# A change to a kernel

A Trainium2 kernel in Tile for eight cores. Each change is traced through the code before it is run; then its result is given, and at the end why.

## The inputs

From the reference program:

~~~python
kernel_name = 'mk_prb_d2_jaxref_r8_b97779'
~~~

The reference program's inputs, by name, type and shape, before any split over the cores:

~~~text
L0_attn_x: bfloat16 [2, 1024, 256]
L0_attn_Wq: bfloat16 [256, 256]
L0_attn_Wk: bfloat16 [256, 256]
L0_attn_Wv: bfloat16 [256, 256]
L0_attn_Wp: bfloat16 [256, 256]
L0_attn_bp: bfloat16 [256]
L0_ffn_W_fc: bfloat16 [1024, 256]
L0_ffn_W_proj: bfloat16 [256, 1024]
L1_attn_wq_a: bfloat16 [192, 256]
L1_attn_q_a_ln_w: bfloat16 [192]
L1_attn_wq_b: bfloat16 [3072, 192]
L1_attn_wkv_a: bfloat16 [128, 256]
L1_attn_kv_a_ln_w: bfloat16 [64]
L1_attn_wkv_b: bfloat16 [4096, 64]
L1_attn_wo: bfloat16 [256, 2048]
L1_ffn_w1: bfloat16 [704, 256]
L1_ffn_w2: bfloat16 [704, 256]
L1_ffn_w3: bfloat16 [256, 704]
~~~

## The kernel

This version passes the check below.

~~~python
import numpy as np
import ml_dtypes
import concourse.bass as bass
from concourse import mybir, masks
CORES = ("core_a", "core_b", "hbm")
G = [list(range(8))]
L0_SHIFT = 50.0
L1_SHIFT = 0.0
RSUM_LO, RSUM_HI = 1e-35, 1e31
MASKED = -3e38
NEVER = -1e30
QK_SCALE = 192.0 ** -0.5
F32_EPS = 1.1920929e-07
def input_shard_spec():
    return {
        "L0_attn_x": (None, CORES, None),
        "L0_attn_Wp": (None, None),
        "L0_ffn_W_fc": (CORES, None),
        "L0_ffn_W_proj": (None, CORES),
        "L1_attn_wq_a": (CORES, None),
        "L1_attn_wkv_a": (CORES, None),
        "L1_attn_wq_b": (CORES, None),
        "L1_attn_wkv_b": (CORES, None),
        "L1_attn_wo": (None, CORES),
        "L1_ffn_w1": (CORES, None),
        "L1_ffn_w2": (CORES, None),
        "L1_ffn_w3": (CORES, None),
    }
def rope_tables():
    inv = 1.0 / 10000.0 ** (np.arange(0, 64, 2, dtype=np.float32) / 64)
    f = np.arange(1024, dtype=np.float32)[:, None] * inv[None, :]
    emb = np.concatenate([f, f], axis=-1)
    return np.cos(emb), np.sin(emb)
def core_table():
    cos, sin = rope_tables()
    tab = np.zeros((8, 128, 658), np.float32)
    ji = np.arange(128)
    for r in range(8):
        pos = 128 * (ji // 16) + 16 * r + ji % 16
        tab[r, :, 0:128] = np.tile(cos[pos].T, (2, 1))
        tab[r, :, 128:256] = np.tile(sin[pos].T, (2, 1))
        tab[r, :, 256:320] = cos[pos]
        s = sin[pos].copy()
        s[:, :32] *= -1.0
        tab[r, :, 320:384] = s
        key = np.arange(128)
        tab[r, :, 384:400] = ((16 * r + np.arange(16))[None, :] >= key[:, None])
        tab[r, :, 400] = 128 * (ji // 16) + 16 * r
        tab[r, :, 401] = ji % 16
        tab[r, :, 402:530] = NEVER * (key[None, :] < key[:, None])
        tab[r, :, 530:658] = np.eye(128)
    return tab.astype(ml_dtypes.bfloat16)
def perm_table():
    m = np.zeros((64, 128), np.float32)
    for d in range(32):
        m[2 * d, d] = 1.0
        m[2 * d + 1, 32 + d] = 1.0
        m[2 * d + 1, 64 + d] = -1.0
        m[2 * d, 96 + d] = 1.0
    return m.astype(ml_dtypes.bfloat16)
def kernel(tc, ins, outs):
    nc = tc.nc
    dt = mybir.dt.bfloat16
    f32 = mybir.dt.float32
    A = mybir.ActivationFunctionType
    ALU = mybir.AluOpType
    AX = mybir.AxisListType
    out = outs[0]
    V, S, P, T = nc.vector, nc.scalar, nc.gpsimd, nc.tensor
    tab_d = nc.inline_tensor(core_table(), name="core_tab")
    perm_d = nc.inline_tensor(perm_table(), name="perm_tab")
    iota_d = nc.inline_tensor(np.arange(1024, dtype=np.float32), name="iota_tab")
    row_d = nc.inline_tensor((np.arange(128)[:, None] + 128 * np.arange(8)[None, :]).astype(np.float32), name="row_tab")
    with tc.sbuf_pool(name="sb", bufs=1) as sb, tc.sbuf_pool(name="wk", bufs=2) as wk, \
            tc.sbuf_pool(name="pt", bufs=6) as pt, \
            tc.psum_pool(name="psS", bufs=2) as psS, tc.psum_pool(name="psA", bufs=2) as psA, \
            tc.psum_pool(name="psG", bufs=2) as psG, tc.manual_schedule():
        made = {}
        def tile(shape, name, dtype=dt):
            if name not in made:
                made[name] = sb.tile(shape, dtype, name=name)
            return made[name]
        def gps(shape, dtype=f32):
            return psG.tile(shape, dtype, name="g")
        def bcast(dst, src, pattern, kind="repeat", **kw):
            with tc.collective(replica_groups=G, shared_outs=[dst], sems=1) as cc:
                inc = cc.remote_dma_broadcast_einops(dst, src, remote_sem=cc.sems[0], **{kind: pattern}, **kw)
                cc.wait_inc(cc.sems[0], inc, acquire=[dst])
        def load(eng, shape, name, src):
            t = tile(shape, name)
            eng.dma_start(out=t[:], in_=src)
            return t
        wqkv = tile([128, 3, 2, 256], "wqkv")
        def load_w(eng, i, n):
            eng.dma_start(out=wqkv[:, i], in_=ins["L0_attn_" + n].rearrange("(c p) e -> p c e", p=128))
        wqb = ins["L1_attn_wq_b"].rearrange("(h d) r -> d h r", d=192)
        x_own = load(nc.sync, [128, 2, 256], "x_own", ins["L0_attn_x"].rearrange("b p e -> p b e"))
        ident = load(S, [128, 128], "ident", tab_d[0, :, 530:658])
        load_w(S, 0, "Wk")
        load_w(nc.sync, 1, "Wq")
        load_w(nc.sync, 2, "Wv")
        wfp = tile([128, 512], "wfp")
        nc.sync.dma_start(out=wfp[:, 0:256], in_=ins["L0_ffn_W_fc"][:, :])
        nc.sync.dma_start(out=wfp[:, 256:512].rearrange("p (c e) -> p c e", c=2), in_=ins["L0_ffn_W_proj"].rearrange("(c p) e -> p c e", p=128))
        wo = load(nc.sync, [128, 2, 256], "wo", ins["L1_attn_wo"].rearrange("(c p) e -> p c e", p=128))
        wkvb = load(nc.sync, [128, 2, 2, 64], "wkvb", ins["L1_attn_wkv_b"].rearrange("(h k d) c -> d h k c", h=2, d=128))
        wqbn = load(nc.sync, [128, 2, 192], "wqbn", wqb[0:128])
        wqbp = load(nc.sync, [64, 2, 192], "wqbp", wqb[128:192])
        perm = load(nc.sync, [64, 128], "perm", perm_d[:, :])
        qw = load(nc.sync, [96, 2], "qw", ins["L1_attn_q_a_ln_w"].rearrange("(c p) -> p c", p=96))
        wqkva = tile([40, 256], "wqkva")
        nc.sync.dma_start(out=wqkva[0:16], in_=ins["L1_attn_wkv_a"][:, :])
        nc.sync.dma_start(out=wqkva[16:40], in_=ins["L1_attn_wq_a"][:, :])
        tri = load(nc.sync, [128, 128], "tri", tab_d[0, :, 402:530])
        w12 = tile([88, 2, 256], "w12")
        nc.sync.dma_start(out=w12[:, 0], in_=ins["L1_ffn_w1"][:, :])
        nc.sync.dma_start(out=w12[:, 1], in_=ins["L1_ffn_w2"][:, :])
        w3 = load(nc.sync, [32, 704], "w3", ins["L1_ffn_w3"][:, :])
        wp = load(nc.sync, [128, 2, 256], "wp", ins["L0_attn_Wp"].rearrange("(c p) e -> p c e", p=128))
        bp = load(nc.sync, [128, 256], "bp", ins["L0_attn_bp"][:].partition_broadcast(128))
        kvw = load(nc.sync, [128, 64], "kvw", ins["L1_attn_kv_a_ln_w"][:].partition_broadcast(128))
        pid = nc.sync.partition_id()
        tab = load(nc.sync, [128, 402], "tab", tab_d[bass.ds(pid, 1), :, 0:402].rearrange("o p f -> (o p) f"))
        negh = tile([128, 6], "negh", f32)
        P.memset(negh[:], -0.5)
        hot = tile([128, 512], "hot")
        V.memset(hot[:], 0.0)
        ones = tile([128, 128], "ones")
        V.memset(ones[:], 1.0)
        heater = [psA.tile([128, 512], f32, name="acc")]
        quiet = []
        def heat(n, spare=None):
            for _ in range(0 if quiet else n):
                T.matmul(heater[0][:] if spare is None else spare[:, 0], hot[:, 0:128], hot[:], start=True, stop=True)
        heat(5)
        shift0 = tile([128, 1], "shift0", f32)
        V.memset(shift0[:], -L0_SHIFT)
        sh1 = tile([128, 1], "sh1", f32)
        V.memset(sh1[:], -L1_SHIFT)
        warm = tile([128, 1], "warm", f32)
        S.preload_act_table_set("natural_log_exp_and_others")
        vtk = tile([128, 2, 16, 32], "vtk")
        Vt = tile([128, 8, 4, 32], "Vt")
        packD = tile([128, 1024], "packD")
        packC = tile([128, 192], "packC")
        def rsqrt(out_, in_):
            P.tensor_tensor(out_, in_, negh[0:in_.shape[0], 0:in_.shape[1]], ALU.pow)
        def ln_bn(x, nm):
            st = tile([128, 2, 6], nm + "st", f32)
            for b in range(2):
                V.bn_stats(st[:, b], x[:, b])
        def ln_stats(x, nm, begun=False):
            if not begun:
                ln_bn(x, nm)
            st = tile([128, 2, 6], nm + "st", f32)
            mv = tile([128, 2, 2], nm + "mv", f32)
            rs = tile([128, 2], nm + "rs", f32)
            for b in range(2):
                V.bn_aggr(mv[:, b], st[:, b])
            V.tensor_scalar(rs[:], mv[:, :, 1], 1e-5, None, ALU.add)
            rsqrt(rs[:], rs[:])
            return mv, rs
        def ln_apply(x, y, mv, rs):
            for b in range(2):
                V.tensor_scalar(y[:, b], x[:, b], mv[:, b, 0:1], rs[:, b:b + 1], ALU.subtract, ALU.mult)
        def transpose2(y, yT):
            ps = gps([128, 2, 256], dt)
            for kc in range(2):
                for b in range(2):
                    T.transpose(ps[:, kc, 128 * b:128 * b + 128], y[:, b, 128 * kc:128 * kc + 128], ident[:])
            V.tensor_copy(yT[:], ps[:])
        P.memset(vtk[:], 1.0)
        P.memset(packC[:], 0.0)
        kvo = tile([128, 8, 2, 65], "kvo")
        P.memset(kvo[:, :, :, 64:65], 1.0)
        xm = tile([128, 2, 256], "xm")
        bcast(xm[:].rearrange("p b e -> p (b e)"), x_own[:].rearrange("p b e -> p (b e)"), "R (S i) f -> S (R i) f", "rearrange")
        wq = tile([128, 512], "wq")
        packA = tile([128, 512], "packA")
        allA = tile([128, 8, 512], "allA")
        gsum = tile([128, 4], "gsum", f32)
        gall = tile([128, 8, 4], "gall", f32)
        packB = tile([128, 80], "packB")
        allB = tile([128, 8, 2, 40], "allB")
        allD = tile([128, 8, 1024], "allD")
        allC1 = tile([128, 4, 8, 88], "allC1")
        allC2 = tile([128, 8, 6, 32], "allC2")
        wpT = tile([128, 2, 256], "wpT")
        woT = tile([128, 2, 256], "woT")
        xnm = tile([128, 2, 256], "xnm")
        xnmT = tile([128, 2, 256], "xnmT")
        h2 = tile([128, 8, 256], "h2")
        x1 = tile([128, 2, 256], "x1", f32)
        x1b = tile([128, 2, 256], "x1b", f32)
        tsc = tile([128, 8], "tsc", f32)
        tscb = tile([128, 8], "tscb")
        tth = tile([128, 2, 8], "tth")
        tg = tile([128, 3, 512], "tg")
        tgv = tg[:].rearrange("p t (n k) -> p t n k", k=64)
        twv = wfp[:].rearrange("p (n k) -> p n k", k=64)
        tb3 = [128, 8, 64]
        def ternary_scale():
            V.tensor_reduce(tsc[:], twv, axis=AX.X, op=ALU.add, apply_absolute_value=True)
            V.tensor_scalar(tscb[:], tsc[:], 1.0 / 64, None, ALU.mult)
            V.tensor_scalar(tscb[:], tscb[:], 1e-8, None, ALU.max)
            V.tensor_scalar(tth[:, 0], tscb[:], 0.5, None, ALU.mult)
            V.tensor_scalar(tth[:, 1], tscb[:], -0.5, None, ALU.mult)
        def ternary_above():
            V.tensor_tensor(tgv[:, 0], twv, tth[:, 0].unsqueeze(2).to_broadcast(tb3), ALU.is_gt)
        def ternary_join():
            V.tensor_tensor(tgv[:, 1], twv, tth[:, 1].unsqueeze(2).to_broadcast(tb3), ALU.is_lt)
            V.tensor_tensor(tgv[:, 2], tgv[:, 0], tgv[:, 1], ALU.subtract)
            V.tensor_tensor(wq[:].rearrange("p (n k) -> p n k", k=64), tgv[:, 2], tscb[:].unsqueeze(2).to_broadcast(tb3), ALU.mult)
        def transposed(dst, blocks, eng):
            ps = gps([128, 2, 256], dt)
            for kc in range(2):
                for o in range(2):
                    T.transpose(ps[:, kc, 128 * o:128 * o + 128], blocks(kc, o), ident[:])
            if eng is S:
                S.activation(dst, ps[:], A.Copy)
            else:
                V.tensor_copy(dst, ps[:])
        xT0 = tile([128, 2, 256], "xT0")
        transposed(xT0[:], lambda kc, o: x_own[:, o, 128 * kc:128 * kc + 128], V)
        mv0, rs0 = ln_stats(x_own, "ln0")
        heat(1)
        wT = tile([128, 2, 3, 256], "wT")
        def weightT(i):
            transposed(wT[:, :, i], lambda kc, o: wqkv[:, i, o, 128 * kc:128 * kc + 128], S)
        okc = tile([128, 2], "okc", f32)
        onecol = tile([128, 1], "onecol", f32)
        V.memset(onecol[:], 1.0)
        def count_safe(col, sums, tmp):
            V.tensor_scalar(tmp, sums, RSUM_LO, None, ALU.is_ge)
            V.scalar_tensor_tensor(tmp, sums, RSUM_HI, tmp, ALU.is_le, ALU.mult, accum_out=okc[:, col:col + 1])
        weightT(0)
        weightT(1)
        pkq = psS.tile([128, 2, 512], f32, name="S")
        pcs = psS.tile([128, 2, 512], f32, name="S")
        cs = tile([128, 3, 256], "cs")
        for kc in range(2):
            T.matmul(pcs[:, 0], ones[:], wT[:, kc, 0:2], start=(kc == 0), stop=(kc == 1))
        S.activation(cs[:, 0:2], pcs[:, 0].rearrange("p (k o) -> p k o", k=2), A.Copy)
        for b in range(2):
            for kc in range(2):
                T.matmul(pkq[:, b], xT0[:, kc, 128 * b:128 * b + 128], wT[:, kc, 0:2], start=(kc == 0), stop=(kc == 1))
        weightT(2)
        nmr = tile([128, 2], "nmr", f32)
        ternary_scale()
        P.memset(packD[:, 256:1024], 0.0)
        V.scalar_tensor_tensor(nmr[:], mv0[:, :, 0], -1.0, rs0[:], ALU.mult, ALU.mult)
        tb = tile([128, 2, 3, 256], "tb")
        kf = tile([128, 2, 16, 16], "kf", f32)
        ktk = tile([128, 2, 16, 32], "ktk")
        qtk = tile([128, 2, 16, 32], "qtk")
        def j16(ap):
            return ap.rearrange("p (j d) -> p j d", d=16)
        def centred(dst, src, b, i):
            V.scalar_tensor_tensor(dst, j16(src), rs0[:, b:b + 1], j16(tb[:, b, i]), ALU.mult, ALU.add)
        for b in range(2):
            V.tensor_scalar(tb[:, b, 0:2], cs[:, 0:2], nmr[:, b:b + 1], None, ALU.mult)
            centred(kf[:, b], pkq[:, b, 0:256], b, 0)
            S.activation(ktk[:, b, :, 0:16], kf[:, b], A.Copy)
            P.tensor_tensor(ktk[:, b, :, 16:32], kf[:, b], ktk[:, b, :, 0:16], ALU.subtract)
            centred(qtk[:, b, :, 0:16], pkq[:, b, 256:512], b, 1)
            S.activation(qtk[:, b, :, 16:32], qtk[:, b, :, 0:16], A.Copy)
        pv = psA.tile([128, 2, 256], f32, name="acc")
        pcv = gps([128, 256])
        for kc in range(2):
            T.matmul(pcv[:], ones[:], wT[:, kc, 2], start=(kc == 0), stop=(kc == 1))
        S.activation(cs[:, 2], pcv[:], A.Copy)
        for b in range(2):
            for kc in range(2):
                T.matmul(pv[:, b], xT0[:, kc, 128 * b:128 * b + 128], wT[:, kc, 2], start=(kc == 0), stop=(kc == 1))
        QT = tile([128, 1024], "QT")
        KT = tile([128, 1024], "KT")
        VT = tile([128, 1024], "VT")
        def heads(src, dst, j0, j1, copy, wide=False):
            ps = psS.tile([128, 2, 16, 64], dt, name="S")[:, 0] if wide else gps([128, 16, 64], dt)[:]
            for b in range(2):
                for j in range(j0, j1):
                    for hh in range(2):
                        h = 2 * b + hh
                        T.transpose(ps[32 * h:32 * h + 32, j - j0], src[64 * hh:64 * hh + 64, b, j, :],
                                    ident[64 * hh:64 * hh + 64, 64 * hh:64 * hh + 64])
            copy(dst[:].rearrange("p (t j) -> p j t", j=16)[:, j0:j1], ps[:, 0:j1 - j0])
        qwf = tile([96, 2], "qwf", f32)
        P.tensor_copy(qwf[:], qw[:])
        def prep_out():
            transposed(woT[:], lambda hd, oc: wo[:, oc, 128 * hd:128 * hd + 128], S)
            ps = gps([128, 2, 40], dt)
            for k in range(2):
                T.transpose(ps[:, k], wqkva[:, 128 * k:128 * k + 128], ident[0:40, 0:40])
            S.activation(packB[:], ps[:].rearrange("p k m -> p (k m)"), A.Copy)
        def prep_q(ck):
            ps = gps([96, 384])
            for hd in range(2):
                T.matmul(ps[:, 64 - 64 * hd:128 - 64 * hd], wqbn[:, hd, 96 * ck:96 * ck + 96], wkvb[:, hd, 0, :], start=True, stop=True)
            for hd in range(2):
                T.matmul(ps[:, 128:384].rearrange("p (k h c) -> p k h c", k=2, h=2)[:, :, hd, :],
                         wqbp[:, hd, 96 * ck:96 * ck + 96], perm[:].rearrange("p (k c) -> p k c", k=2), start=True, stop=True)
            V.tensor_scalar(packD[0:96, 256 + 384 * ck:256 + 384 * ck + 384], ps[:], qwf[:, ck:ck + 1], None, ALU.mult)
        gather = tc.collective(replica_groups=G, shared_outs=[allB[:], allA[:], allD[:], gall[:]], sems=4)
        cc = gather.__enter__()
        def share(k, dst, src):
            inc = cc.remote_dma_broadcast_einops(dst, src, remote_sem=cc.sems[k], repeat="R p f -> S p R f")
            cc.wait_inc(cc.sems[k], inc, acquire=[dst])
        def bg_share():
            share(2, allA[:], packA[:])
            share(0, allB[:].rearrange("p r k m -> p r (k m)"), packB[:])
        def bg_packA():
            ps = gps([128, 4, 128], dt)
            for k in range(2):
                T.transpose(ps[:, k], wq[:, 128 * k:128 * k + 128], ident[:])
                T.transpose(ps[:, 2 + k], wq[:, 256 + 128 * k:384 + 128 * k], ident[:])
            S.copy(packA[:], ps[:].rearrange("p a b -> p (a b)"))
        ternary_above()
        ternary_join()
        prep_out()
        heads(qtk, QT, 0, 16, S.copy, True)
        heads(ktk, KT, 0, 8, V.tensor_copy, True)
        heads(ktk, KT, 8, 16, V.tensor_copy)
        heat(1)
        bg_packA()
        heat(3)
        bg_share()
        def bg_vtk(b):
            V.tensor_scalar(tb[:, b, 2], cs[:, 2], nmr[:, b:b + 1], None, ALU.mult)
            centred(vtk[:, b, :, 0:16], pv[:, b], b, 2)
        def bg_VT(k):
            heads(vtk, VT, 8 * k, 8 * k + 8, V.tensor_copy)
        def bg_Vt():
            for half in range(2):
                ps = gps([128, 4, 128], dt)
                for k in range(4):
                    T.transpose(ps[:, k], VT[:, 512 * half + 128 * k:512 * half + 128 * k + 128], ident[:])
                V.tensor_copy(Vt[:, 4 * half:4 * half + 4].rearrange("p k h d -> p k (h d)"), ps[:])
        def bg_wcomb():
            ps = gps([128, 256])
            for hd in range(2):
                T.matmul(ps[64 * hd:64 * hd + 64, :], wkvb[:, hd, 1, :], woT[:, hd, :], start=True, stop=True)
            V.tensor_copy(packD[:, 0:256], ps[:])
        w12q = tile([88, 2, 256], "w12q")
        w12g = tile([88, 2, 256], "w12g")
        w3q = tile([32, 704], "w3q")
        w3g = tile([32, 704], "w3g")
        packW = tile([128, 4, 88], "packW")
        gs1 = tile([128, 4], "gs1", f32)
        gth = tile([128, 2, 3], "gth", f32)
        ones32 = tile([128, 128], "ones32", f32)
        fr = tile([128, 2], "fr", f32)
        hold = {}
        def bg_gsum():
            V.memset(gsum[:], 0.0)
            V.memset(ones32[:], 1.0)
            V.tensor_reduce(gsum[0:88, 0:2], w12[:], axis=AX.X, op=ALU.add, apply_absolute_value=True)
            V.tensor_reduce(gsum[0:32, 2:3], w3[:], axis=AX.X, op=ALU.add, apply_absolute_value=True)
        def bg_share2():
            share(3, gall[:], gsum[:])
            share(1, allD[:], packD[:])
            gather.__exit__(None, None, None)
        def bg_wpT():
            transposed(wpT[:], lambda kc, oc: wp[:, oc, 128 * kc:128 * kc + 128], V)
        def bg_gs1():
            V.tensor_reduce(gs1[:], gall[:].rearrange("p r k -> p k r"), axis=AX.X, op=ALU.add)
        def bg_gth():
            ps = gps([128, 4])
            T.matmul(ps[:], ones32[:], gs1[:], start=True, stop=True)
            V.tensor_scalar(gth[:, 0], ps[:, 0:3], 1.0 / (704 * 256), 1e-8, ALU.mult, ALU.add)
            V.tensor_scalar(gth[:, 1], gth[:, 0], -0.5, None, ALU.mult)
            V.tensor_scalar(gth[:, 0], gth[:, 0], 0.5, None, ALU.mult)
        def bg_w12():
            for i in range(2):
                V.tensor_scalar(w12g[:, i], w12[:, i], gth[0:88, 1, i:i + 1], None, ALU.is_lt)
                V.scalar_tensor_tensor(w12q[:, i], w12[:, i], gth[0:88, 0, i:i + 1], w12g[:, i], ALU.is_gt, ALU.subtract)
        def bg_w3():
            V.tensor_scalar(w3g[:], w3[:], gth[0:32, 1, 2:3], 0.5, ALU.is_lt, ALU.mult)
            V.tensor_scalar(w3q[:], w3[:], gth[0:32, 0, 2:3], 0.5, ALU.is_gt, ALU.mult)
            V.tensor_tensor(w3q[:], w3q[:], w3g[:], ALU.subtract)
        def bg_packW():
            ps = gps([128, 352], dt)
            for i in range(2):
                for kc in range(2):
                    T.transpose(ps[:, 176 * i + 88 * kc:176 * i + 88 * kc + 88], w12q[:, i, 128 * kc:128 * kc + 128], ident[0:88, 0:88])
            V.tensor_copy(packW[:].rearrange("p k m -> p (k m)"), ps[:])
        def bg_packC():
            ps = gps([128, 192], dt)
            for k in range(6):
                n = 128 if k < 5 else 64
                T.transpose(ps[0:n, 32 * k:32 * k + 32], w3q[:, 128 * k:128 * k + n], ident[0:32, 0:32])
            V.tensor_copy(packC[:, 0:160], ps[:, 0:160])
            V.tensor_copy(packC[0:64, 160:192], ps[0:64, 160:192])
        def bg_shareC():
            with tc.collective(replica_groups=G, shared_outs=[allC1[:], allC2[:]], sems=1) as cc:
                inc = 0
                for k in range(4):
                    inc += cc.remote_dma_broadcast_einops(allC1[:, k], packW[:, k], remote_sem=cc.sems[0], repeat="R p f -> S p R f")
                inc += cc.remote_dma_broadcast_einops(allC2[:].rearrange("p r k m -> p r (k m)"), packC[:], remote_sem=cc.sems[0], repeat="R p f -> S p R f")
                cc.wait_inc(cc.sems[0], inc, acquire=[allC1[:], allC2[:]])
        def bg_hid(r2):
            ps = gps([128, 2, 256])
            for u in range(2):
                r = 2 * r2 + u
                for kc in range(2):
                    T.matmul(ps[:, u], allA[:, r, 128 * kc:128 * kc + 128], xnmT[:, kc, :], start=(kc == 0), stop=(kc == 1))
            sl = slice(2 * r2, 2 * r2 + 2)
            hr = wk.tile([128, 2, 256], dt, name="hr")
            V.tensor_scalar(hr[:], ps[:], 0.0, None, ALU.max)
            V.tensor_tensor(h2[:, sl], hr[:], hr[:], ALU.mult)
        gj = tile([128, 128], "gj", f32)
        def bg_gram(b):
            ps = gps([128, 128])
            for r in range(8):
                hb = h2[:, r, 128 * b:128 * b + 128]
                T.matmul(ps[:], hb, hb, start=(r == 0), stop=(r == 7))
            V.scalar_tensor_tensor(gj[:], ps[:], 1.0 / 1024, ident[:], ALU.mult, ALU.mult, accum_out=fr[:, b:b + 1])
        def bg_fr():
            V.tensor_scalar(fr[:], fr[:], F32_EPS, None, ALU.add)
            rsqrt(fr[:], fr[:])
        def bg_proj(b, k):
            if k == 0:
                hold[b] = gps([128, 256])
            for r in range(4 * k, 4 * k + 4):
                T.matmul(hold[b][:], h2[:, r, 128 * b:128 * b + 128], allA[:, r, 256:512], start=(r == 0), stop=(r == 7))
        xb = tile([128, 2, 256], "xb", f32)
        def bg_bias():
            P.tensor_tensor(xb[:], xm[:], bp[:].unsqueeze(1).to_broadcast([128, 2, 256]), ALU.add)
        def bg_x1(b):
            V.scalar_tensor_tensor(x1b[:, b], hold[b][:], fr[:, b:b + 1], xb[:, b], ALU.mult, ALU.add)
        ctxS = tile([128, 8, 128], "ctxS")
        steps = [(c, kb) for c in range(2) for kb in range(4 * c + 4)]
        accs = {}
        ptiles = {}
        def scores0(s, hp):
            c, kb = steps[s]
            o = max(0, 128 * kb - 512 * c)
            n = 512 - o
            diag = kb >= 4 * c
            if hp == 0:
                ptiles[s] = pt.tile([128, 4, 512], dt, name="p")
            p = ptiles[s]
            st = psS.tile([128, 2, 512], f32, name="S")
            for u in range(2):
                h = 2 * hp + u
                T.matmul(st[:, u, 0:n], KT[32 * h:32 * h + 32, 128 * kb:128 * kb + 128],
                         QT[32 * h:32 * h + 32, 512 * c + o:512 * c + 512], start=True, stop=not diag)
            if diag:
                for u in range(2):
                    T.matmul(st[:, u, 0:128], ident[:], tri[:], start=False, stop=True)
            S.activation(p[:, 2 * hp:2 * hp + 2, 0:n], st[:, :, 0:n], A.Exp, bias=shift0[:], scale=0.25)
        def values0(s):
            c, kb = steps[s]
            o = max(0, 128 * kb - 512 * c)
            n = 512 - o
            if kb == 0:
                accs[c] = psA.tile([128, 512], f32, name="acc")
            acc = accs[c]
            p = ptiles.pop(s)
            for h in range(4):
                T.matmul(acc[32 * h:32 * h + 32, o:512], Vt[:, kb, h, :], p[:, h, 0:n],
                         start=(kb == 0), stop=(kb == 4 * c + 3))
            if kb == 4 * c + 3:
                (S.copy if c else V.tensor_copy)(ctxS[:, :, 64 * c:64 * c + 64].rearrange("p s (j i) -> p j s i", i=16),
                                                 acc[:].rearrange("p (j s i) -> p j s i", j=4, s=8))
        V_ = values0
        def S_(s, *between):
            scores0(s, 0)
            for f in between:
                f()
            scores0(s, 1)
        S_(0)
        bg_vtk(0)
        bg_vtk(1)
        ln1 = ln_stats(xm, "ln1")
        bg_bias()
        bg_VT(0)
        S_(1, lambda: bg_VT(1))
        ln_apply(xm, xnm, *ln1)
        S_(2, lambda: heat(1), bg_Vt)
        transpose2(xnm, xnmT)
        S_(3, lambda: V_(0))
        prep_q(0)
        V_(1)
        S_(4, lambda: V_(2), lambda: bg_hid(0))
        V_(3)
        bg_hid(1)
        S_(5, lambda: prep_q(1))
        V_(4)
        bg_hid(2)
        S_(6, bg_wcomb)
        bg_hid(3)
        V_(5)
        bg_gsum()
        bg_share2()
        S_(7, lambda: V_(6))
        bg_gram(0)
        S_(8, lambda: bg_gram(1), bg_fr)
        V_(7)
        bg_wpT()
        S_(9, lambda: bg_proj(0, 0))
        V_(8)
        S_(10, lambda: bg_proj(0, 1))
        V_(9)
        S_(11, lambda: bg_x1(0))
        V_(10)
        V_(11)
        bg_proj(1, 0)
        bg_proj(1, 1)
        bg_x1(1)
        bg_gs1()
        def exact_rows(lhsT, rhs, pos, scale, values):
            st = psS.tile([128, 2, 512], f32, name="S")
            for u in range(2):
                T.matmul(st[:, u], lhsT, rhs[u], start=True, stop=True)
            xs = pt.tile([128, 2, 512], f32, name="p")
            xpq = pt.tile([128, 2, 8, 128], dt, name="p")
            xp, xpT = xpq[:, 0], xpq[:, 1]
            mx = tile([128, 1], "mx", f32)
            V.tensor_scalar(xs[:], tile([128, 2, 512], "iota", f32)[:], pos, MASKED, ALU.is_gt, ALU.mult)
            V.tensor_tensor(xs[:], st[:], xs[:], ALU.add)
            V.tensor_reduce(mx[:], xs[:].rearrange("p u k -> p (u k)"), axis=AX.X, op=ALU.max)
            V.tensor_scalar(mx[:], mx[:], -scale, None, ALU.mult)
            S.activation(xp.rearrange("p j k -> p (j k)"), xs[:].rearrange("p u k -> p (u k)"), A.Exp, bias=mx[:], scale=scale)
            ps = gps([128, 8, 128], dt)
            for j in range(8):
                T.transpose(ps[:, j], xp[:, j], ident[:])
            V.tensor_copy(xpT, ps[:])
            ps = gps([128, values[0].shape[-1]])
            for j in range(8):
                T.matmul(ps[:], xpT[:, j], values[j], start=(j == 0), stop=(j == 7))
            return ps
        def exact0():
            nc.sync.dma_start(out=tile([128, 2, 512], "iota", f32)[:].rearrange("p u k -> p (u k)"), in_=iota_d[:].partition_broadcast(128))
            rows = load_f32(row_d)
            xo = tile([128, 4, 32], "xo")
            xr = tile([128, 1], "xr", f32)
            for qb in range(8):
                for h in range(4):
                    hs = slice(32 * h, 32 * h + 32)
                    ps = exact_rows(QT[hs, 128 * qb:128 * qb + 128], [KT[hs, 512 * u:512 * u + 512] for u in range(2)],
                                    rows[:, qb:qb + 1], 0.25, [Vt[:, j, h, :] for j in range(8)])
                    V.reciprocal(xr[:], ps[:, 16:17])
                    V.tensor_scalar(xo[:, h], ps[:], xr[:], None, ALU.mult)
                ps = gps([128, 128], dt)
                T.transpose(ps[:], xo[:].rearrange("p h d -> p (h d)"), ident[:])
                V.tensor_copy(ctxS[:, :, 16 * qb:16 * qb + 16], ps[:].rearrange("p (s i) -> p s i", i=16))
        def load_f32(src):
            t = tile([128, 8], "rows", f32)
            nc.sync.dma_start(out=t[:], in_=src[:, :])
            return t
        p1 = []
        def after_attention(exact):
            ctxR = tile([128, 8, 128], "ctxR")
            bcast(ctxR[:], ctxS[:], "R p S f -> S p R f", "rearrange")
            if not exact:
                for k in range(4):
                    pp = pt.tile([128, 2, 8, 128], dt, name="p")
                    for u in range(2):
                        j = 2 * k + u
                        if j:
                            P.memset(pp[:, u, :, 0:16 * j], 0.0)
                        p1.append(pp[:, u])
            ctx = tile([128, 2, 8, 2, 16], "ctx")
            rc = tile([128, 8, 4], "rc", f32)
            ps = gps([128, 8, 4, 32], dt)
            for k in range(8):
                T.transpose(ps[:, k].rearrange("p h d -> p (h d)"), ctxR[:, k], ident[:])
            V.reciprocal(rc[:], ps[:, :, :, 16])
            for b in range(2):
                V.tensor_tensor(ctx[:, b], ps[:, :, 2 * b:2 * b + 2, 0:16],
                                rc[:, :, 2 * b:2 * b + 2].unsqueeze(3).to_broadcast([128, 8, 2, 16]), ALU.mult)
            heat(3)
            ctxT = tile([128, 2, 2, 128], "ctxT")
            for b in range(2):
                ps = gps([128, 2, 128], dt)
                for kc in range(2):
                    T.transpose(ps[:, kc], ctx[:, b, 4 * kc:4 * kc + 4].rearrange("p r h d -> p (r h d)"), ident[:])
                (V.tensor_copy if b == 0 else S.copy)(ctxT[:, b], ps[:])
            xc = tile([128, 2, 256], "xc")
            st1 = tile([128, 2, 6], "st1", f32)
            mv1 = tile([128, 2, 2], "mv1", f32)
            v16 = tile([128, 3, 2], "v16", f32)
            r16 = tile([128, 3, 2], "r16", f32)
            v1, rs1 = v16[:, 0], r16[:, 0]
            xcT = tile([128, 2, 256], "xcT")
            sx = tile([128, 2], "sx", f32)
            for b in range(2):
                ps = gps([128, 256])
                for kc in range(2):
                    T.matmul(ps[:], ctxT[:, b, kc], wpT[:, kc, :], start=(kc == 0), stop=(kc == 1))
                V.scalar_tensor_tensor(x1[:, b], ps[:], 1.0, x1b[:, b], ALU.mult, ALU.add, accum_out=sx[:, b:b + 1])
                V.tensor_scalar(xc[:, b], x1[:, b], 256.0, sx[:, b:b + 1], ALU.mult, ALU.subtract)
                heat(3)
                ps = gps([128, 2, 128], dt)
                for kc in range(2):
                    T.transpose(ps[:, kc], xc[:, b, 128 * kc:128 * kc + 128], ident[:])
                (S.copy if b == 0 else V.tensor_copy)(xcT[:, :, 128 * b:128 * b + 128], ps[:])
            for b in range(2):
                V.bn_stats(st1[:, b], x1[:, b])
            for b in range(2):
                V.bn_aggr(mv1[:, b], st1[:, b])
            V.tensor_scalar(v1, mv1[:, :, 1], 1e-5, 65536.0, ALU.add, ALU.mult)
            ev1 = tile([128, 2], "ev1", f32)
            V.tensor_scalar(ev1[:], v1, 1e-6, None, ALU.mult)
            heat(2)
            lkv = gps([128, 2, 128])
            lq = psA.tile([128, 2, 192], f32, name="acc")
            for dst, lo, hi in ((lkv, 0, 16), (lq, 16, 40)):
                for b in range(2):
                    for kc in range(2):
                        T.matmul(dst[:, b], xcT[:, kc, 128 * b:128 * b + 128], allB[:, :, kc, lo:hi], start=(kc == 0), stop=(kc == 1))
            heat(8)
            ktok = tile([128, 2, 128], "ktok")
            qn = tile([128, 2, 192], "qn")
            ss = tile([128, 4], "ss", f32)
            rr = r16[:, 1:3].rearrange("p k b -> p (k b)")
            junk = tile([128, 192], "junk")
            for b in range(2):
                S.activation(junk[:, 0:64], lkv[:, b, 0:64], A.Square, scale=0.125, accum_out=ss[:, b:b + 1])
            for b in range(2):
                S.activation(junk[:], lq[:, b], A.Square, scale=192.0 ** -0.5, accum_out=ss[:, 2 + b:3 + b])
            kp = lkv[:, :, 64:128].rearrange("p b (n t) -> p b t n", t=2)
            ka = tile([128, 2, 64], "ka")
            kb_ = tile([128, 2, 64], "kb_")
            kpe = tile([128, 2, 64], "kpe")
            def rope(k, w):
                return tab[:, 256 + 32 * k:256 + 32 * k + 32 * w].rearrange("p (t n) -> p t n", t=w).unsqueeze(1).to_broadcast([128, 2, w, 32])
            V.tensor_tensor(ka[:].rearrange("p b (t n) -> p b t n", t=2), kp, rope(0, 2), ALU.mult)
            for t in range(2):
                V.tensor_tensor(kb_[:, :, 32 * t:32 * t + 32].unsqueeze(2), kp[:, :, 1 - t:2 - t], rope(2 + t, 1), ALU.mult)
            V.tensor_tensor(kpe[:], ka[:], kb_[:], ALU.add)
            S.activation(v16[:, 0], v1, A.Ln)
            for b in range(2):
                S.activation(v16[:, 1:3, b], ss[:].rearrange("p (k b) -> p k b", k=2)[:, :, b], A.Ln, bias=ev1[:, b:b + 1])
            S.activation(r16[:], v16[:], A.Exp, scale=-0.5)
            for b in range(2):
                V.tensor_scalar(ktok[:, b, 0:64], kpe[:, b], rs1[:, b:b + 1], None, ALU.mult)
            for b in range(2):
                V.scalar_tensor_tensor(ktok[:, b, 64:128], lkv[:, b, 0:64], rr[:, b:b + 1], kvw[:], ALU.mult, ALU.mult)
            kTl = tile([128, 2, 128], "kTl")
            ps = gps([128, 2, 128], dt)
            for b in range(2):
                T.transpose(ps[:, b], ktok[:, b], ident[:])
            V.tensor_copy(kTl[:], ps[:])
            kvl = tile([128, 2, 64], "kvl")
            for b in range(2):
                S.activation(qn[:, b], lq[:, b], A.Copy, scale=rr[:, 2 + b:3 + b])
            S.preload_act_table_set("exp_and_others")
            qlT = tile([96, 2, 256], "qlT")
            ps = gps([96, 2, 256], dt)
            for b in range(2):
                for ck in range(2):
                    T.transpose(ps[:, ck, 128 * b:128 * b + 128], qn[:, b, 96 * ck:96 * ck + 96], ident[:])
            V.tensor_copy(qlT[:], ps[:])
            V.tensor_copy(kvl[:], ktok[:, :, 64:128])
            if not exact:
                count_safe(0, rc[:], tile([128, 8, 4], "oks", f32)[:])
            heat(2)
            kTg = tile([128, 8, 2, 128], "kTg")
            kvg = tile([128, 8, 2, 64], "kvg")
            with tc.collective(replica_groups=G, shared_outs=[kTg[:], kvg[:]], sems=2) as cc:
                inc = cc.remote_dma_broadcast_einops(kTg[:].rearrange("p r b t -> p r (b t)"), kTl[:].rearrange("p b t -> p (b t)"),
                                                     remote_sem=cc.sems[0], repeat="R p f -> S p R f")
                cc.wait_inc(cc.sems[0], inc, acquire=[kTg[:]])
                inc = cc.remote_dma_broadcast_einops(kvg[:].rearrange("p j b c -> p j (b c)"), kvl[:].rearrange("p b c -> p (b c)"),
                                                     remote_sem=cc.sems[1], repeat="R (j i) f -> S (R i) j f", sizes={"i": 16})
                cc.wait_inc(cc.sems[1], inc, acquire=[kvg[:]])
            kTA = tile([128, 2, 8, 128], "kTA")
            kTB = tile([128, 2, 8, 128], "kTB")
            def key_blocks(b):
                src = kTg[:, :, b, :].rearrange("p r (j i) -> p j r i", i=16)
                if b == 0:
                    S.copy(kTB[0:64, b].rearrange("p j (r i) -> p j r i", i=16), src[64:128])
                V.tensor_copy(kTA[:, b].rearrange("p j (r i) -> p j r i", i=16), src)
                V.tensor_copy(kTB[64:128, b], kTA[0:64, b])
                if b == 1:
                    V.tensor_copy(kTB[0:64, b], kTA[64:128, b])
                P.tensor_copy(kvo[:, :, b, 0:64], kvg[:, :, b, :])
            qT = tile([128, 2, 2, 8, 128], "qT")
            cossin = tab[:, 0:256].rearrange("p (k t) -> p k t", k=2).unsqueeze(2).to_broadcast([128, 2, 2, 128])
            wqv = allD[0:96, :, 256:1024].rearrange("p r (k m) -> p r k m", k=2)
            def queries(b, c, early=False):
                if early:
                    st = psS.tile([128, 2, 512], f32, name="S")
                    psp = st[:, 0].rearrange("p (k u t) -> p k u t", k=2, u=2)
                    psa = gps([128, 2, 128])[:]
                else:
                    psp = gps([128, 2, 2, 128])[:]
                    psa = gps([128, 2, 128])[:]
                Rs = slice(2 * c, 2 * c + 2)
                for k in range(3):
                    for u in range(2):
                        for ck in range(2):
                            T.matmul(psp[:, k, u] if k < 2 else psa[:, u], wqv[:, 2 * c + u, ck, (128 + 128 * k) % 384:(128 + 128 * k) % 384 + 128],
                                     qlT[:, ck, 128 * b:128 * b + 128], start=(ck == 0), stop=(ck == 1))
                if early:
                    yield
                c12 = wk.tile([128, 2, 2, 128], dt, name="c12")
                V.tensor_tensor(c12[:], psp, cossin, ALU.mult)
                S.activation(qT[0:64, 1, b, Rs, :], psa[0:64], A.Copy)
                S.activation(qT[64:128, 0, b, Rs, :], psa[64:128], A.Copy)
                V.tensor_tensor(qT[0:64, 0, b, Rs, :], c12[0:64, 0], c12[0:64, 1], ALU.add)
                V.tensor_tensor(qT[64:128, 1, b, Rs, :], c12[64:128, 0], c12[64:128, 1], ALU.add)
                yield
            hid = tile([128, 6, 256], "hid")
            def ffn_chunk(k):
                n = 128 if k < 5 else 64
                ps = gps([128, 2, 256])
                for i in range(2):
                    for kc in range(2):
                        T.matmul(ps[0:n, i], allC1[:, 2 * i + kc].rearrange("p r m -> p (r m)")[:, 128 * k:128 * k + n], xlT[:, kc, :],
                                 start=(kc == 0), stop=(kc == 1))
                th = wk.tile([128, 256], f32, name="th")
                S.activation(th[0:n], ps[0:n, 0], A.Tanh, scale=0.5)
                V.scalar_tensor_tensor(hid[0:n, k], th[0:n], 1.0, ps[0:n, 1], ALU.add, ALU.mult)
            def ffn_out(b):
                ps = gps([128, 256])
                for k in range(6):
                    n = 128 if k < 5 else 64
                    T.matmul(ps[:], hid[0:n, k, 128 * b:128 * b + 128], allC2[0:n, :, k, :], start=(k == 0), stop=(k == 5))
                add_out(b, ps)
            xT = tile([128, 8, 2, 128], "xT")
            rcs = tile([128, 4, 2, 4], "rcs", f32)
            ob = tile([128, 2, 256], "ob")
            bad = tile([1, 1], "bad", f32)
            bads = tile([1, 8, 1], "bads", f32)
            anybad = tile([1, 1], "anybad", mybir.dt.int32)
            og = tile([128, 2, 8, 256], "og")
            of = out.rearrange("b (j p) e -> p j b e", p=128)
            parts = [0, 0]
            def add_out(b, ps):
                parts[b] += 1
                if parts[b] < 3:
                    V.tensor_tensor(x1[:, b], ps[:], x1[:, b], ALU.add)
                else:
                    V.tensor_tensor(ob[:, b], ps[:], x1[:, b], ALU.add)
                    with tc.collective(replica_groups=G, shared_outs=[og[:, b], bads[:]], sems=3) as cc:
                        if b == 1 and not exact:
                            inc = cc.remote_dma_broadcast_einops(bads[:], bad[:], remote_sem=cc.sems[2], repeat="R p f -> S p R f")
                            cc.wait_inc(cc.sems[2], inc, acquire=[bads[:]])
                        for k in range(2):
                            half = og[:, b, 4 * k:4 * k + 4]
                            inc = cc.remote_dma_broadcast_einops(half, ob[64 * k:64 * k + 64, b], remote_sem=cc.sems[k],
                                                                 repeat="R (j i) f -> S (R i) j f", sizes={"i": 16})
                            cc.wait_inc(cc.sems[k], inc, acquire=[half])
                    for k in range(2):
                        nc.sync.dma_start(out=of[:, 4 * k:4 * k + 4, b, :], in_=og[:, b, 4 * k:4 * k + 4])
            def attn_out(b, q4):
                ps = gps([128, 256])
                for R in range(4 * q4, 4 * q4 + 4):
                    T.matmul(ps[:], xT[:, R, b, :], allD[:, R, 0:256], start=(R == 4 * q4), stop=(R == 4 * q4 + 3))
                add_out(b, ps)
            def run(g):
                for _ in g:
                    pass
            first = [queries(0, c, True) for c in range(2)]
            for g in first:
                next(g)
            heat(6)
            run(first[0])
            run(first[1])
            key_blocks(0)
            xl = tile([128, 2, 256], "xl")
            xlT = tile([128, 2, 256], "xlT")
            def bg_xl():
                for b in range(2):
                    V.tensor_scalar(xl[:, b], xc[:, b], rs1[:, b:b + 1], None, ALU.mult)
            work = {
                1: [lambda: run(queries(0, 2))], 3: [lambda: run(queries(0, 3))], 4: [bg_xl], 5: [lambda: transpose2(xl, xlT)],
                6: [lambda: run(queries(1, 0))], 8: [lambda: run(queries(1, 1))], 13: [lambda: key_blocks(1), lambda: run(queries(1, 2))],
                15: [lambda: run(queries(1, 3))], 16: [lambda: ffn_chunk(0)], 17: [lambda: ffn_chunk(1)], 18: [lambda: ffn_chunk(2)],
                19: [lambda: ffn_chunk(3)], 22: [lambda: ffn_chunk(4)], 23: [lambda: ffn_chunk(5)], 24: [lambda: ffn_out(0)], 27: [lambda: ffn_out(1)],
            }
            if not exact:
                for s, f in ((2, bg_gth), (2, bg_w12), (4, bg_packW), (7, bg_w3), (9, bg_packC), (9, bg_shareC)):
                    work.setdefault(s, []).append(f)
            m16 = tab[:, 384:400].unsqueeze(1).to_broadcast([128, 8, 16])
            def normalise(b, q4, aa):
                last = b == 1 and q4 == 1
                rc1 = rcs[:, 2 * b + q4]
                xn = wk.tile([128, 4, 2, 64], dt, name="xn")
                for u in range(2):
                    V.reciprocal(rc1[:, u], aa[u][:, :, 64])
                    V.tensor_tensor(xn[:, :, u, :], aa[u][:, :, 0:64], rc1[:, u].unsqueeze(2).to_broadcast([128, 4, 64]), ALU.mult)
                if last:
                    count_safe(1, rcs[:], tile([128, 4, 2, 4], "okt", f32)[:])
                    okn = tile([128, 1], "okn", f32)
                    V.tensor_tensor(okn[:], okc[:, 0:1], okc[:, 1:2], ALU.add)
                    heat(4, psS.tile([128, 2, 512], f32, name="S"))
                yield
                if last:
                    pst = [gps([128, 2, 128], dt) for _ in range(2)]
                    for k in range(4):
                        T.transpose(pst[k // 2][:, k % 2], xn[:, k].rearrange("p u c -> p (u c)"), ident[:])
                    pn = psS.tile([128, 2, 512], f32, name="S")
                    T.matmul(pn[0:1, 0, 0:1], okn[:], onecol[:], start=True, stop=True)
                    V.tensor_copy(xT[:, 4 * q4:4 * q4 + 2, b, :], pst[0][:])
                    S.copy(xT[:, 4 * q4 + 2:4 * q4 + 4, b, :], pst[1][:])
                    V.tensor_scalar(bad[:], pn[0:1, 0, 0:1], 128.0 * 64 - 0.5, None, ALU.is_lt)
                else:
                    ps = gps([128, 4, 128], dt)
                    for k in range(4):
                        T.transpose(ps[:, k], xn[:, k].rearrange("p u c -> p (u c)"), ident[:])
                    V.tensor_copy(xT[:, 4 * q4:4 * q4 + 4, b, :], ps[:])
                yield
                attn_out(b, q4)
                yield
            steps1 = [(b, q4, j) for b in range(2) for q4 in range(2) for j in (0, 7, 1, 6, 2, 5, 3, 4)]
            acc1 = {}
            pend = []
            def scores1(s):
                b, q4, j = steps1[s]
                n = 128 - 16 * j
                st = psS.tile([128, 2, 512], f32, name="S")
                sv = st[:, :, 0:4 * n].rearrange("p u (h q) -> p u h q", q=n)
                for u, kk in enumerate((kTA, kTB)):
                    T.matmul(sv[:, u], kk[:, b, j, :], qT[:, u, b, 4 * q4:4 * q4 + 4, 16 * j:128], start=True, stop=True)
                p = p1[j]
                S.activation(p[:, :, 16 * j:128].rearrange("p (u h) q -> p u h q", u=2), sv, A.Exp, bias=sh1[:], scale=QK_SCALE)
            def mask1(s):
                j = steps1[s][2]
                diag = p1[j][:, :, 16 * j:16 * j + 16]
                V.tensor_tensor(diag, diag, m16, ALU.mult)
            def values1(s):
                b, q4, j = steps1[s]
                if j == 0:
                    acc1[b, q4] = (psA.tile([128, 4, 65], f32, name="acc"), psA.tile([128, 4, 65], f32, name="acc"))
                aa = acc1[b, q4]
                p = p1[j]
                for h in range(8):
                    T.matmul(aa[h // 4][:, h % 4], p[:, h], kvo[:, j, b, :], start=(j == 0 and h % 4 == 0), stop=(j == 4 and h % 4 == 3))
                if j == 4:
                    g = normalise(b, q4, aa)
                    next(g)
                    pend.append(g)
            if exact:
                for s in sorted(work):
                    for f in work[s]:
                        f()
                own = tile([128, 1], "own", f32)
                V.tensor_tensor(own[:], tab[:, 400:401], tab[:, 401:402], ALU.add)
                xo = tile([128, 2, 64], "xo1")
                xr = tile([128, 1], "xr", f32)
                for b in range(2):
                    for R in range(8):
                        for u, kk in enumerate((kTA, kTB)):
                            ps = exact_rows(qT[:, u, b, R, :], [kk[:, b, 4 * v:4 * v + 4, :] for v in range(2)], own[:], QK_SCALE,
                                            [kvo[:, j, b, :] for j in range(8)])
                            V.reciprocal(xr[:], ps[:, 64:65])
                            V.tensor_scalar(xo[:, u], ps[:, 0:64], xr[:], None, ALU.mult)
                        ps = gps([128, 128], dt)
                        T.transpose(ps[:], xo[:].rearrange("p u c -> p (u c)"), ident[:])
                        V.tensor_copy(xT[:, R, b, :], ps[:])
                    attn_out(b, 0)
                    attn_out(b, 1)
                return
            for s in range(35):
                if s >= 3 and (s % 8 != 3 or s == 3):
                    if s % 8 == 4 and s > 4:
                        values1(s - 4)
                    values1(s - 3)
                if s < 32:
                    scores1(s)
                if 1 <= s < 33:
                    mask1(s - 1)
                if pend and s % 8 not in (2, 3) and next(pend[0], 1):
                    pend.pop(0)
                for f in work.get(s, ()):
                    f()
            for g in pend:
                for _ in g:
                    pass
            V.tensor_reduce(anybad[:], bads[:].rearrange("p r k -> p (r k)"), axis=AX.X, op=ALU.max)
            return anybad
        flag = nc.values_load(after_attention(False)[0:1, 0:1], min_val=0, max_val=1)
        with tc.If(flag > 0):
            quiet.append(1)
            exact0()
            after_attention(True)
~~~

## The check

Each version is built for the chip and then run in the instruction-level simulator with its race detector on. The run must end, and the outputs must be finite and agree with the reference within bounds. A version can fail by a data race, a semaphore race, a deadlock, NaN or inf, wrong values, a read of memory that it has not written, or a refusal by the build. The simulator fills memory that was never written with NaN and refuses most reads of bytes that still belong to an earlier tile. Tile gives a tile its slot at its first write; tiles of one tag take their slots in the order in which the code first writes them, while other ready work may be reordered; a deadlock over slots is found when the kernel is built. The race detector takes semaphore waits and drains, with what follows from them, as order. Queue order serves between TensorE's matmuls and transposes, except in the row-tile case below; on another engine it does not order a compute instruction's write after an earlier compute instruction's read, whatever the distance. It also counts as data races, when nothing orders them, two engines on one PSUM bank and 32-partition quadrant, reads included; two matmuls from different row tiles of one tiling mode into one bank and quadrant; and two Pool instructions in which different Q7 cores both read or both write the same 16 partitions, the cores being counted from each operand's start partition. A wait on an engine's compute instruction covers its earlier compute instructions. Most reads of SBUF or PSUM bytes last written under another tensor's name are refused, padding included.

## Change 1, to the kernel above

~~~diff
--- before.py
+++ after.py
@@ -435,19 +435,23 @@
             c, kb = steps[s]
             o = max(0, 128 * kb - 512 * c)
             n = 512 - o
+            w = 2 if n <= 256 else 1
             diag = kb >= 4 * c
             if hp == 0:
                 ptiles[s] = pt.tile([128, 4, 512], dt, name="p")
             p = ptiles[s]
             st = psS.tile([128, 2, 512], f32, name="S")
-            for u in range(2):
-                h = 2 * hp + u
-                T.matmul(st[:, u, 0:n], KT[32 * h:32 * h + 32, 128 * kb:128 * kb + 128],
-                         QT[32 * h:32 * h + 32, 512 * c + o:512 * c + 512], start=True, stop=not diag)
+            sv = st[:, :, 0:w * n].rearrange("p u (k q) -> p u k q", k=w)
+            for k in range(w):
+                for u in range(2):
+                    h = 2 * (hp + k) + u
+                    T.matmul(sv[:, u, k], KT[32 * h:32 * h + 32, 128 * kb:128 * kb + 128],
+                             QT[32 * h:32 * h + 32, 512 * c + o:512 * c + 512], start=(k == 0), stop=not diag)
             if diag:
                 for u in range(2):
-                    T.matmul(st[:, u, 0:128], ident[:], tri[:], start=False, stop=True)
-            S.activation(p[:, 2 * hp:2 * hp + 2, 0:n], st[:, :, 0:n], A.Exp, bias=shift0[:], scale=0.25)
+                    T.matmul(sv[:, u, :, 0:128], ident[:], tri[:].unsqueeze(1).to_broadcast([128, w, 128]), start=False, stop=True)
+            pv_ = p[:, 2 * hp:2 * hp + 2 * w, 0:n].rearrange("p (k u) q -> p u k q", u=2)
+            S.activation(pv_, sv, A.Exp, bias=shift0[:], scale=0.25)
         def values0(s):
             c, kb = steps[s]
             o = max(0, 128 * kb - 512 * c)
@@ -467,7 +471,8 @@
             scores0(s, 0)
             for f in between:
                 f()
-            scores0(s, 1)
+            if s not in (2, 3, 10, 11):
+                scores0(s, 1)
         S_(0)
         bg_vtk(0)
         bg_vtk(1)
@@ -475,38 +480,34 @@
         bg_bias()
         bg_VT(0)
         S_(1, lambda: bg_VT(1))
+        heat(1)
+        S_(2, bg_Vt)
         ln_apply(xm, xnm, *ln1)
-        S_(2, lambda: heat(1), bg_Vt)
-        transpose2(xnm, xnmT)
         S_(3, lambda: V_(0))
+        S_(4, lambda: transpose2(xnm, xnmT), lambda: V_(1))
         prep_q(0)
-        V_(1)
-        S_(4, lambda: V_(2), lambda: bg_hid(0))
+        S_(5, lambda: V_(2), lambda: bg_hid(0))
         V_(3)
         bg_hid(1)
-        S_(5, lambda: prep_q(1))
-        V_(4)
+        S_(6, lambda: prep_q(1), lambda: V_(4))
         bg_hid(2)
-        S_(6, bg_wcomb)
+        S_(7, bg_wcomb, lambda: V_(5))
         bg_hid(3)
-        V_(5)
         bg_gsum()
         bg_share2()
-        S_(7, lambda: V_(6))
-        bg_gram(0)
-        S_(8, lambda: bg_gram(1), bg_fr)
+        S_(8, lambda: V_(6), bg_wpT)
         V_(7)
-        bg_wpT()
-        S_(9, lambda: bg_proj(0, 0))
+        S_(9, lambda: bg_gram(0))
         V_(8)
-        S_(10, lambda: bg_proj(0, 1))
+        S_(10, lambda: bg_gram(1), bg_fr)
+        S_(11)
         V_(9)
-        S_(11, lambda: bg_x1(0))
         V_(10)
         V_(11)
-        bg_proj(1, 0)
-        bg_proj(1, 1)
-        bg_x1(1)
+        for b in range(2):
+            bg_proj(b, 0)
+            bg_proj(b, 1)
+            bg_x1(b)
         bg_gs1()
         def exact_rows(lhsT, rhs, pos, scale, values):
             st = psS.tile([128, 2, 512], f32, name="S")
~~~

### Trace

1. The diff in order.
 - `scores0`: new `w` (2 when `n <= 256`, else 1). The view `sv` splits the `psS` tile `st` per bank into `w` pieces of `n` columns. The matmul loop covers heads `2*(hp+k)+u`, with `start=(k == 0)`. The mask matmul covers `w` pieces with a broadcast `tri`. The Exp writes `pv_`, a regrouped view of the `pt` tile.
 - `S_`: skips the second `scores0` for s in 2, 3, 10, 11.
 - The schedule: moves `heat(1)`, `bg_Vt`, `ln_apply`, `transpose2`, `prep_q`, `bg_hid`, `bg_wcomb`, `bg_wpT` and `bg_gram`. The `bg_proj`/`bg_x1` pairs now run after `V_(11)` in a loop over b, with tags "g", "acc" and "p".

2. Which steps take `w = 2`? `steps` holds c=0, kb 0..3, then c=1, kb 0..7. For s=0, o=0 and n=512; s=1 gives n=384; s=2 gives o=256, n=256; s=3 gives n=128. For s=4..8, n=512; s=9 gives o=128, n=384; s=10 gives o=256, n=256; s=11 gives n=128. So `w` is 2 at exactly 2, 3, 10 and 11, the same set as in `if s not in (2, 3, 10, 11)`. No head is missed and none is done twice.

3. Does `pv_` put each head where `values0` reads it? With hp=0 and w=2, `p[:, 0:4, 0:n]` regroups as `(k u)`, so head 2k+u lands at index 2k+u, returned to the order u, k by `"p (k u) q -> p u k q"`. `values0` reads `p[:, h, 0:n]` for h 0..3. The bytes match and are written by the Exp under the same tile. With w=1 and hp=1, the heads are 2 and 3 and the slice is 2:4, as before.

4. Are the shapes and banks legal? `st` is [128, 2, 512] fp32, 4096 bytes per partition, so u selects one 2 KiB bank each. At s=2, `sv` covers 2*256=512 columns per bank; at s=3, 256. Every matmul output has n ≤ 256 columns there. The mask output `sv[:, u, :, 0:128]` has 2*128=256 columns, inside its bank, and its rhs is `tri` repeated by a zero step, 256 elements. The Exp reads PSUM and writes SBUF from ScalarE, partitions from dim 0. Nothing there is illegal.

5. Does `start=(k == 0)` give right sums in order? Head 0 with start clears the has_written bits of bank u=0 over all four quadrants, writes columns 0..255 and sets their bits. Head 2 without start finds columns 256..511 clear and overwrites. The mask then adds on set bits in both pieces. In issue order the values are right; this is the idiom the Trainium skill gives on its PSUM page, start only on the first matmul of the bank with disjoint columns. It depends on head 0 landing before head 2.

6. Is that order guaranteed? The lhsT is `KT[32 * h:32 * h + 32, ...]`, K=32, starting at partition 32h, so head h runs on row tile h. At s=2 the issue is:
 - h=0, row tile 0, bank 0, columns 0..255;
 - h=1, row tile 1, bank 1, columns 0..255;
 - h=2, row tile 2, bank 0, columns 256..511;
 - h=3, row tile 3, bank 1, columns 256..511.

 Each output spans 128 partitions, so all four quadrants. Heads 0 and 2 share bank 0 from different row tiles of one tiling mode (K=32, M=128), and heads 1 and 3 share bank 1.

7. Does something wait between h=0 and h=2? Only the h=1 matmul lies between, on the same queue. No other engine takes part, and the Exp that would give a semaphore comes after all of them. The matmuls share one PSUM tile, and the Trainium skill's PSUM page says different row tiles may not access one bank at the same time, leaving it to software to synchronise them. The check states that TensorE queue order does not serve across row tiles and counts such a pair as a data race; for two TensorE instructions Tile adds queue order only. This pair is therefore unordered.

8. Was the old code subject to the same thing? In `before.py` each `st` held two heads, u=0 in bank 0 and u=1 in bank 1, so each row tile had its own bank, and the other pair took a fresh slot. Reuse of a slot goes through the Exp release, which orders it. In `heads`, row tiles hh=0 and 1 write quadrants h=2b+hh: 0 and 2 from hh=0, 1 and 3 from hh=1, so no quadrant is shared. The mask matmul with `ident[:]` has K=128, another tiling mode. Only the new packing mixes row tiles of one mode in a bank and quadrant.

9. Could a slot deadlock at build come earlier?
 - Tag "p", 6 slots: before V_(0) inside `S_(3)`, p0..p3 are live; afterwards at most five; at the end 9, 10, 11.
 - Tag "acc", 2 slots: `heater` and `pv`; `accs[0]` is first written in V_(0), after `bg_vtk` has read `pv`; `accs[1]` in V_(4), after V_(3) copies out.
 - Tag "g": the loop over b holds a single `hold[b]` from `bg_proj(b, 0)` to `bg_x1(b)`.

 No cycle appears.

10. Are moved reads still after their writers? `bg_Vt` follows `bg_VT(1)` in S_(1) and precedes V_(0). `transpose2` in S_(4) follows `ln_apply` and precedes `bg_hid(0)`. `prep_q(0)`, `prep_q(1)` and `bg_wcomb` all precede `bg_share2`. `bg_hid(3)` precedes `bg_gram(0)`, and `bg_fr` precedes both `bg_x1` calls. These close.

11. Weighing: the values in order, the slots and the operands hold. Steps 2, 3, 10 and 11 each place two row tiles in one bank and all its quadrants with nothing but queue order between, on every schedule. The forecast is a data race, first met at s=2 between heads 0 and 2.

Verdict before the run: it fails with a data race (chance of passing: 5 in 100).

### Result

The version failed with a data race.

~~~text
concourse.bass_interp.WorkerRaceCondition: Worker process crashed during simulation: 2 (exit code 1), 3 (exit code 1), 5 (exit code 1), 8 (exit code 1)
Worker 2 raised bass_rust.PsumBankConflict: PSUM bank conflict (core 1): PE WRITE(S_583) and the earlier PE WRITE(S_583) both use PSUM bank 0, partitions 0-31, and nothing orders them: the earlier instruction is PE instruction #516 and engine PE is only synchronized with PE instructions through #440. PSUM collision: two Tensor Engine matmuls from different row tiles (stationary operands at SBUF partitions 0 and 64, tiling mode 32x128) write the same PSUM bank quadrant (partitions 0-127 and 0-127) without ordering. The PE array runs different row tiles of one tiling mode concurrently; on trn2 t [cut]
Prior Instruction I-584 :  PE Matmult wait:S[Activation_88]>=16 out=[dt.float32@S_583_set:[[1024, 128], [1, 256]]] in=[dt.bfloat16@QT_292_set+256:[[1024, 32], [1, 256]], dt.bfloat16@KT_293_set+256:[[1024, 32], [1, 128]]] start_tensor_calc=True stop_tensor_calc=False tile_size=(32, 128) tile_position=(0, 0) ldweights=False  layer=timed_kernel
Current Instruction I-586 :  PE Matmult out=[dt.float32@S_583_set+256:[[1024, 128], [1, 256]]] in=[dt.bfloat16@QT_292_set+65792:[[1024, 32], [1, 256]], dt.bfloat16@KT_293_set+65792:[[1024, 32], [1, 128]]] start_tensor_calc=False stop_tensor_calc=False tile_size=(32, 128) tile_position=(64, 0) ldweights=False  layer=timed_kernel
Prior Instruction Traceback:
File "kernel.py", line 484, in kernel
S_(2, bg_Vt)
File "kernel.py", line 471, in S_
scores0(s, 0)
File "kernel.py", line 448, in scores0
T.matmul(sv[:, u, k], KT[32 * h:32 * h + 32, 128 * kb:128 * kb + 128],
~~~

## Trying a fix

Steps 6 and 7 found it: I-584 is head 0 (row tile 0), I-586 head 2 (row tile 64), both in bank 0 of S_583 at s=2. Keeping one Exp, a repair must remove the mixed row tiles: zero-padded queries allow one 128-row matmul per bank.

~~~diff
--- before.py
+++ after.py
@@ -274,4 +274,6 @@
                 T.matmul(pv[:, b], xT0[:, kc, 128 * b:128 * b + 128], wT[:, kc, 2], start=(kc == 0), stop=(kc == 1))
         QT = tile([128, 1024], "QT")
+        qz = tile([128, 2, 2, 2, 256], "qz")
+        P.memset(qz[:], 0.0)
         KT = tile([128, 1024], "KT")
         VT = tile([128, 1024], "VT")
@@ -443,9 +445,11 @@
             st = psS.tile([128, 2, 512], f32, name="S")
             sv = st[:, :, 0:w * n].rearrange("p u (k q) -> p u k q", k=w)
-            for k in range(w):
-                for u in range(2):
-                    h = 2 * (hp + k) + u
-                    T.matmul(sv[:, u, k], KT[32 * h:32 * h + 32, 128 * kb:128 * kb + 128],
-                             QT[32 * h:32 * h + 32, 512 * c + o:512 * c + 512], start=(k == 0), stop=not diag)
+            for u in range(2):
+                if w == 2:
+                    T.matmul(sv[:, u], KT[:, 128 * kb:128 * kb + 128], qz[:, u, c, :, o - 256:256], start=True, stop=not diag)
+                else:
+                    h = 2 * hp + u
+                    T.matmul(sv[:, u, 0], KT[32 * h:32 * h + 32, 128 * kb:128 * kb + 128],
+                             QT[32 * h:32 * h + 32, 512 * c + o:512 * c + 512], start=True, stop=not diag)
             if diag:
                 for u in range(2):
@@ -481,4 +485,7 @@
         bg_VT(0)
         S_(1, lambda: bg_VT(1))
+        for h in range(4):
+            V.tensor_copy(qz[32 * h:32 * h + 32, h % 2, :, h // 2, :],
+                          QT[32 * h:32 * h + 32, :].rearrange("p (c q) -> p c q", c=2)[:, :, 256:512])
         heat(1)
         S_(2, bg_Vt)
~~~

In steps 2, 3, 10 and 11 each bank now gets one full-height matmul, then the mask with the same row tile, so queue order serves. Products with the padding add zero, since KT is finite. The output is at most 512 columns. The new tile costs 4096 bytes per partition, against roughly 200 KB in use of about 208 KiB. The risks are that total and a second fault in the moved schedule; both look small. Chance of passing: 87 in 100.

The patched version passed the check.

The pass confirms the cure: at s=2, 3, 10 and 11 both heads of a bank come from one matmul over 128 partitions, so no two row tiles meet there. The merged Exp and the moved schedule stay, and the build accepted the 4096 added bytes per partition. Given up are the 32-row tiles at those steps, whose matmuls could overlap, and four Vector copies and a Pool memset are added. The try's "must" is too strong: a semaphore wait or a drain between the two matmuls of a bank would also order them and keep one Exp. The patched version was not run on a chip.

## Why change 1 failed

The deciding rule, in the check, the message and the Trainium skill's PSUM page: queue order does not separate matmuls of different row tiles of one tiling mode in one bank and quadrant, even at disjoint columns. Before the change, each bank of an `st` tile held one head. On a chip the fault is real: the skill's PSUM page records error 1004 for such writes at 4 or more fp32 columns per matmul, and these have 256 or 128.

The trace in hindsight. The forecast of the trace was right, and steps 6 and 7 decided it.

Step 1 gives the `bg_proj`/`bg_x1` pairs the tags "g", "acc" and "p", but they take only "g".

The failing version was built before it ran, and a deadlock over slots is found at the build, so step 9's finding of no deadlock is borne out. That run stopped at s=2. The patched version keeps the moved schedule and the regrouped Exp and ran to the end, which bears out steps 3 and 10.

To carry over. When matmuls whose operands take only part of the array's rows, at different start partitions, are packed into one PSUM bank, check whether two row tiles of one tiling mode write the same quadrant. Disjoint columns and queue order do not separate them; a semaphore wait or a drain between them does.
